# A change to a kernel

A Trainium2 kernel in Tile for eight cores. Each change is traced through the code before it is run; then its result is given, and at the end why.

## The inputs

From the reference program:

~~~python
kernel_name = 'mk_adj_resnorm_d4_adj_r2_1aa055'
~~~

The reference program's inputs, by name, type and shape, before any split over the cores:

~~~text
x: bfloat16 [8, 1024, 128]
adj: bfloat16 [8, 1024, 1024]
nodemask: bfloat16 [8, 1024]
L0_gnn_Wq: bfloat16 [128, 128]
L0_gnn_Wk: bfloat16 [128, 128]
L0_gnn_Wv: bfloat16 [128, 128]
L0_gnn_Wo: bfloat16 [128, 128]
L0_gnn_bo: bfloat16 [128]
L1_gnn_W_w: bfloat16 [128, 128]
L1_gnn_W_b: bfloat16 [128]
L1_gnn_a_w: bfloat16 [256]
L1_gnn_a_b: bfloat16 [1]
L2_gnn_W: bfloat16 [128, 128]
L2_gnn_bW: bfloat16 [128]
L2_gnn_wai: bfloat16 [1, 128]
L2_gnn_bai: bfloat16 [1]
L2_gnn_waj: bfloat16 [1, 128]
L2_gnn_baj: bfloat16 [1]
L3_gnn_W: bfloat16 [128, 128]
L3_gnn_b: bfloat16 [128]
~~~

## The kernel

This version passes the check below. Lines that stand in the diff are not repeated here, as marked.

~~~python
# ... lines 1 to 6 stand in the diff
ACT = mybir.ActivationFunctionType
OP = mybir.AluOpType
PSUM = bass.MemoryType.PSUM
EPS = 1e-5
def input_shard_spec():
    ax = ("core_a", "core_b", "hbm")
    return {
        "x": (ax, None, None),
        "adj": (ax, None, None),
        "nodemask": (ax, None),
    }
def kernel(tc, ins, outs):
    nc = tc.nc
    out = outs[0]
    NB = 8
    pe, dve, act, pool = nc.tensor, nc.vector, nc.scalar, nc.gpsimd
    QBS = [(0, 1), (1, 2), (3, 2), (5, 2), (7, 1)]
    with contextlib.ExitStack() as es:
        cst = es.enter_context(tc.tile_pool(name="cst", bufs=1))
# ... lines 26 to 33 stand in the diff
        ms.enter_context(tc.manual_schedule())
        x_nat = big.tile([128, NB, 128], BF, name="x_nat")
        nc.sync.dma_start(x_nat[:], ins["x"][0, :, :].rearrange("(p b) f -> p b f", b=NB))
        wn = [big.tile([128, 128], BF, name=f"wn{i}") for i in range(7)]
        wnames = ["L0_gnn_Wq", "L0_gnn_Wk", "L0_gnn_Wv", "L0_gnn_Wo", "L1_gnn_W_w", "L2_gnn_W", "L3_gnn_W"]
        act.dma_start(wn[1][:], ins[wnames[1]][:, :])
        act.dma_start(wn[0][:], ins[wnames[0]][:, :])
# ... lines 41 to 46 stand in the diff
            t = big.tile([128, nb, 1024], BF, name=f"an{b0}")
            nc.sync.dma_start(t[:], av[:, b0:b0 + nb, :])
            for i in range(nb):
                an[b0 + i] = t[:, i, :]
        nc.sync.dma_start(wn[2][:], ins[wnames[2]][:, :])
        for b0, nb in [(1, 2), (3, 2), (5, 3)]:
            t = big.tile([128, nb, 1024], BF, name=f"an{b0}")
            nc.sync.dma_start(t[:], av[:, b0:b0 + nb, :])
            for i in range(nb):
                an[b0 + i] = t[:, i, :]
        for i in range(3, 7):
            nc.sync.dma_start(wn[i][:], ins[wnames[i]][:, :])
        cols = cst.tile([128, 8], BF, name="cols")
        nc.sync.dma_start(cols[:, 0:1], ins["L1_gnn_a_w"][128:256].unsqueeze(1))
        nc.sync.dma_start(cols[:, 1:2], ins["L2_gnn_wai"][0, :].unsqueeze(1))
        nc.sync.dma_start(cols[:, 2:3], ins["L2_gnn_waj"][0, :].unsqueeze(1))
        nc.sync.dma_start(cols[:, 3:4], ins["L2_gnn_bW"][:].unsqueeze(1))
        nc.sync.dma_start(cols[:, 4:5], ins["L2_gnn_bai"][:].partition_broadcast(128))
        nc.sync.dma_start(cols[:, 5:6], ins["L2_gnn_baj"][:].partition_broadcast(128))
# ... lines 66 to 71 stand in the diff
        dve.memset(ones1[:], 1.0)
        epst = cst.tile([128, 2], F32, name="epst")
        dve.memset(epst[:, 0:1], EPS)
        dve.memset(epst[:, 1:2], 1.0 + 1e-8)
        hmb = cst.tile([128, 8, 128], BF, name="hmb")
        hm = cst.tile([128, 8], F32, name="hm")
        dve.memset(hm[:], 1.0)
        pool.affine_select(out=hm[:], in_=hm[:], pattern=[[-16, 8]], compare_op=OP.is_ge, fill=0.0, base=0, channel_multiplier=1)
        pool.affine_select(out=hm[:], in_=hm[:], pattern=[[16, 8]], compare_op=OP.is_ge, fill=0.0, base=15, channel_multiplier=-1)
        dve.tensor_copy(hmb[:], hm[:].unsqueeze(2).to_broadcast([128, 8, 128]))
        xT = [big.tile([128, 512], BF, name=f"xT{i}") for i in range(2)]
        wT = [big.tile([128, 132], BF, name=f"wT{i}") for i in range(7)]
        wqk = big.tile([128, 2, 128], BF, name="wqk")
        kT = [big.tile([128, 512], BF, name=f"kT{i}") for i in range(2)]
        qm = [big.tile([128, 8, 128 * nb], BF, name=f"qm{i}") for i, (b0, nb) in enumerate(QBS)]
        vp = [big.tile([128, 4, 8, 17], BF, name=f"vp{i}") for i in range(2)]
# ... lines 88 to 99 stand in the diff
            return xT[b // 4][:, (b % 4) * 128:(b % 4 + 1) * 128]
        def kTb(b):
            return kT[b // 4][:, (b % 4) * 128:(b % 4 + 1) * 128]
        psS = tc.alloc_tile_pool(name="psS", bufs=3, space=PSUM)
        pw = psM.tile([128, 2, 128], BF, name="pw", tag="m")
        tr(pw[:, 0, :], wn[1][:])
        tr(pw[:, 1, :], wn[0][:])
        px0 = psA.tile([128, 4, 128], BF, name="px0", tag="acc")
# ... lines 108 to 125 stand in the diff
            for c in range(8):
                tr(pt[:, c, :], an[b][:, c:1024:8])
            yield
            dst = AT[:, :, b * 128:(b + 1) * 128]
            dve.tensor_copy(dst, pt[:])
            dve.tensor_scalar(WT[:, :, b * 128:(b + 1) * 128], dst, 1e-6, None, op0=OP.add)
            pool.tensor_scalar(MT[:, :, b * 128:(b + 1) * 128], dst, 0.0, None, op0=OP.is_gt)
            yield
        def q_block(qi):
            b0, nb = QBS[qi]
            pq = psM.tile([128, 256], F32, name="pq", tag="m")
            for i in range(nb):
                pe.matmul(pq[:, i * 128:(i + 1) * 128], lhsT=wqk[:, 1, :], rhs=xTb(b0 + i), start=True, stop=True)
            yield
            qs = wk.tile([128, 256], BF, name="qs", tag="qs")
            dve.tensor_copy(qs[:, 0:128 * nb], pq[:, 0:128 * nb])
            for h in range(8):
                dve.tensor_scalar(qm[qi][:, h, :], qs[:, 0:128 * nb], hm[:, h:h + 1], None, op0=OP.mult)
            yield
        def k_half1():
            pk = psM.tile([128, 512], F32, name="pk", tag="m")
            pe.matmul(pk[:], lhsT=wqk[:, 0, :], rhs=xT[1][:], start=True, stop=True)
            dve.tensor_copy(kT[1][:], pk[:])
            yield
        def v_half(hf):
            if hf == 0:
                pw = psM.tile([128, 128], BF, name="pw", tag="m")
                tr(pw[:], wn[2][:])
                dve.tensor_copy(wT[2][:, 0:128], pw[:])
                yield
            pool.memset(vp[hf][:, :, :, 16:17], 1.0)
            pv = psM.tile([128, 4, 128], F32, name="pv", tag="m")
            for b in range(4):
                pe.matmul(pv[:, b, :], lhsT=xT[hf][:, b * 128:(b + 1) * 128], rhs=wT[2][:, 0:128], start=True, stop=True)
            dve.tensor_copy(vp[hf][:, :, :, 0:16], pv[:].rearrange("p b (h d) -> p b h d", d=16))
            yield
        wai_bc = cst.tile([128, 128], BF, name="wai_bc")
        bw_bc = cst.tile([128, 128], BF, name="bw_bc")
# ... lines 164 to 223 stand in the diff
        def post0(qi, acc):
            b0, nb = QBS[qi]
            bs = slice(b0, b0 + nb)
            r = sm.tile([128, 2, 8], F32, name="r", tag="r")
            dve.reciprocal(r[:, 0:nb, :], acc[:, 0:nb, :, 16])
            at = wk.tile([128, 2, 8, 16], BF, name="at", tag="at")
            dve.tensor_tensor(
                out=at[:, 0:nb].rearrange("p a h d -> p (a h) d"), in0=acc[:, 0:nb, :, 0:16].rearrange("p a h d -> p (a h) d"),
                in1=r[:, 0:nb].rearrange("p a h -> p (a h)").unsqueeze(2).to_broadcast([128, nb * 8, 16]), op=OP.mult)
            yield
            pt2 = psM.tile([128, 2, 128], BF, name="pt2", tag="m")
            for i in range(nb):
                tr(pt2[:, i, :], at[:, i, :, :].rearrange("p h d -> p (h d)"))
            atT = wk.tile([128, 2, 128], BF, name="atT", tag="atT")
            dve.tensor_copy(atT[:, 0:nb], pt2[:, 0:nb])
# ... lines 239 to 246 stand in the diff
                tr(pt3[:, i, :], y1[:, b0 + i, :])
            yT = wk.tile([128, 2, 128], BF, name="yT", tag="yT")
            dve.tensor_copy(yT[:, 0:nb], pt3[:, 0:nb])
            mv = sm.tile([128, 2, 2], F32, name="mv", tag="mv")
            for i in range(nb):
                dve.bn_stats(out=st1[:, b0 + i, :], in_=y1[:, b0 + i, :])
            for i in range(nb):
                dve.bn_aggr(out=mv[:, i, :], in_=st1[:, b0 + i, :])
# ... lines 255 to 261 stand in the diff
                dve.tensor_copy(hs[:, bs, :], ph[:, 0:nb])
                src = hs[:, bs, :]
            else:
                src = ph
            yield
            for i in range(nb):
                act.activation(ef[:, b0 + i:b0 + i + 1], src[:, i, 128:129], ACT.Exp, scale=rs1[:, b0 + i:b0 + i + 1])
            yield
            for i in range(nb):
                b = b0 + i
                dve.tensor_scalar(g1[:, b, 0:128], src[:, i, 0:128], rs1[:, b:b + 1], ef[:, b:b + 1], op0=OP.mult, op1=OP.mult)
            pool.tensor_copy(g1[:, bs, 128], ef[:, bs])
# ... lines 274 to 280 stand in the diff
                yield from g
        units = []
        for qi, (b0, nb) in enumerate(QBS):
            for kt in range(8):
                for g in range(nb):
                    units.append((qi, b0, nb, kt, g))
        NU = len(units)
        sc, pt_, accs = {}, {}, {}
        def emit_qk(u):
            qi, b0, nb, kt, g = units[u]
            nh = 8 // nb
            s = psS.tile([128, nh, 128 * nb], F32, name="s", tag="s")
            for w in range(2):
                hh = nh // 2
                pe.matmul(s[:, hh * w:hh * (w + 1), :], lhsT=kTb(kt), rhs=qm[qi][:, g * nh + hh * w:g * nh + hh * (w + 1), :], start=True, stop=True)
            sc[u] = s
        def emit_exp(u):
            qi, b0, nb, kt, g = units[u]
            nh = 8 // nb
# ... lines 300 to 311 stand in the diff
        def emit_av(u):
            qi, b0, nb, kt, g = units[u]
            nh = 8 // nb
            if kt == 0 and g == 0:
                accs[qi] = psA.tile([128, 2, 8, 17], F32, name="acc", tag="acc")
            acc = accs[qi]
            p = pt_.pop(u)
            for hh in range(nh):
                for i in range(nb):
                    pe.matmul(
# ... lines 322 to 339 stand in the diff
                    next(bg[0])
# ... lines 341 to 350 stand in the diff
                emit_exp(u)
            if u + 2 < NU:
                emit_qk(u + 2)
# ... lines 354 to 363 stand in the diff
                qi, b0, nb, kt, g = units[ua]
                if kt == 7 and g == nb - 1 and qi < len(QBS) - 1:
                    pg_ = post0(qi, accs[qi])
                    next(pg_)
# ... lines 368 to 454 stand in the diff
        ss3 = cst.tile([128, NB], F32, name="ss3")
        rs3 = cst.tile([128, NB], F32, name="rs3")
# ... lines 457 to 523 stand in the diff
~~~

## The check

Each version is built for the chip and then run in the instruction-level simulator with its race detector on. The run must end, and the outputs must be finite and agree with the reference within bounds. A version can fail by a data race, a semaphore race, a deadlock, NaN or inf, wrong values, a read of memory that it has not written, or a refusal by the build. The simulator fills memory that was never written with NaN and refuses most reads of bytes that still belong to an earlier tile. Tile gives a tile its slot at its first write; tiles of one tag take their slots in the order in which the code first writes them, while other ready work may be reordered; a deadlock over slots is found when the kernel is built.

## Change 1, to the kernel above

~~~diff
--- before.py
+++ after.py
@@ -1,6 +1,7 @@
 import contextlib
 import concourse.bass as bass
 from concourse import mybir
+from concourse.libnrt import PhysicalAddress, get_dma_mask_from_physical, logical_to_physical_core_id
 from concourse.masks import make_identity
 BF = mybir.dt.bfloat16
 F32 = mybir.dt.float32
@@ -26,8 +27,8 @@
         big = es.enter_context(tc.tile_pool(name="big", bufs=1))
         wk = es.enter_context(tc.tile_pool(name="wk", bufs=2))
         sm = es.enter_context(tc.tile_pool(name="sm", bufs=4))
-        ep = es.enter_context(tc.tile_pool(name="ep", bufs=6))
-        pp = es.enter_context(tc.tile_pool(name="pp", bufs=6))
+        ep = es.enter_context(tc.tile_pool(name="ep", bufs=8))
+        pp = es.enter_context(tc.tile_pool(name="pp", bufs=8))
         psM = es.enter_context(tc.tile_pool(name="psM", bufs=1, space=PSUM))
         psA = es.enter_context(tc.tile_pool(name="psA", bufs=1, space=PSUM))
         ms = contextlib.ExitStack()
@@ -41,6 +42,8 @@
         act.preload_act_table_set("natural_log_exp_and_others")
         ident = cst.tile([128, 128], BF, name="ident")
         make_identity(nc, ident[:])
+        cen = cst.tile([128, 128], BF, name="cen")
+        pool.tensor_scalar(cen[:], ident[:], 1.0 / 128.0, None, op0=OP.subtract)
         av = ins["adj"][0, :, :].rearrange("(p b) j -> p b j", b=NB)
         an = [None] * NB
         for b0, nb in [(0, 1)]:
@@ -66,6 +69,7 @@
         rows = cst.tile([1, 4, 128], BF, name="rows")
         for i, n in enumerate(["L0_gnn_bo", "L1_gnn_W_b", "L2_gnn_bW", "L3_gnn_b"]):
             nc.sync.dma_start(rows[:, i, :], ins[n][:].unsqueeze(0))
+        pid = nc.sync.partition_id()
         nmask = cst.tile([128, NB], BF, name="nmask")
         nc.sync.dma_start(nmask[:], ins["nodemask"][0, :].rearrange("(p b) -> p b", b=NB))
         ones1 = cst.tile([1, 128], BF, name="ones1")
@@ -88,12 +92,13 @@
         AT = big.tile([128, NB, 1024], BF, name="AT")
         WT = big.tile([128, NB, 1024], BF, name="WT")
         MT = big.tile([128, NB, 1024], BF, name="MT")
-        xb = big.tile([128, NB, 128], F32, name="xb")
         hs = big.tile([128, NB, 129], F32, name="hs")
         y1 = big.tile([128, NB, 128], BF, name="y1")
         x1b = big.tile([128, NB, 128], F32, name="x1b")
         g1 = big.tile([128, NB, 130], BF, name="g1")
-        bias_bc = cst.tile([128, 4, 128], F32, name="bias_bc")
+        bias_bc = cst.tile([128, 2, 128], F32, name="bias_bc")
+        wTa = big.tile([128, 4, 132], BF, name="wTa")
+        rowc = cst.tile([1, 3, 132], BF, name="rowc")
         def tr(ps_ap, in_ap):
             pe.transpose(ps_ap, in_ap, ident[:])
         def xTb(b):
@@ -108,18 +113,22 @@
         for b in range(4):
             tr(px0[:, b, :], x_nat[:, b, :])
         dve.tensor_copy(wqk[:], pw[:])
-        act.copy(xT[0][:], px0[:].rearrange("p b f -> p (b f)"))
+        dve.tensor_copy(xT[0][:, 0:128], px0[:, 0, :])
+        act.copy(xT[0][:, 128:512], px0[:, 1:4, :].rearrange("p b f -> p (b f)"))
+        pq = psM.tile([128, 128], F32, name="pq", tag="m")
+        pe.matmul(pq[:], lhsT=wqk[:, 1, :], rhs=xTb(0), start=True, stop=True)
+        pk = psS.tile([128, 512], F32, name="pk", tag="s")
+        pe.matmul(pk[:, 0:128], lhsT=wqk[:, 0, :], rhs=xTb(0), start=True, stop=True)
+        qs0 = wk.tile([128, 256], BF, name="qs0", tag="qs")
+        dve.tensor_copy(qs0[:, 0:128], pq[:])
+        act.copy(kT[0][:, 0:128], pk[:, 0:128])
+        for h in range(2):
+            dve.tensor_tensor(out=qm[0][:, 4 * h:4 * h + 4, :], in0=hmb[:, 4 * h:4 * h + 4, :], in1=qs0[:, 0:128].unsqueeze(1).to_broadcast([128, 4, 128]), op=OP.mult)
+        pe.matmul(pk[:, 128:512], lhsT=wqk[:, 0, :], rhs=xT[0][:, 128:512], start=True, stop=True)
+        act.copy(kT[0][:, 128:512], pk[:, 128:512])
         px1 = psS.tile([128, 4, 128], BF, name="px1", tag="s")
         for b in range(4):
             tr(px1[:, b, :], x_nat[:, 4 + b, :])
-        pq = psM.tile([128, 128], F32, name="pq", tag="m")
-        pe.matmul(pq[:], lhsT=wqk[:, 1, :], rhs=xTb(0), start=True, stop=True)
-        pk = psA.tile([128, 512], F32, name="pk", tag="acc")
-        pe.matmul(pk[:], lhsT=wqk[:, 0, :], rhs=xT[0][:], start=True, stop=True)
-        qs0 = wk.tile([128, 256], BF, name="qs0", tag="qs")
-        dve.tensor_copy(qs0[:, 0:128], pq[:])
-        act.copy(kT[0][:], pk[:])
-        dve.tensor_tensor(out=qm[0][:], in0=hmb[:], in1=qs0[:, 0:128].unsqueeze(1).to_broadcast([128, 8, 128]), op=OP.mult)
         dve.tensor_copy(xT[1][:], px1[:].rearrange("p b f -> p (b f)"))
         def at_block(b):
             pt = psM.tile([128, 8, 128], BF, name="pt", tag="m")
@@ -164,60 +173,46 @@
         wsum = cst.tile([128, 1], BF, name="wsum")
         va = cst.tile([128, 128], BF, name="va")
         cab = cst.tile([128, 2], F32, name="cab")
-        wms = cst.tile([128, 4], F32, name="wms")
-        def center_rows(dst, src, mcol):
-            dve.tensor_reduce(out=mcol, in_=src, axis=mybir.AxisListType.X, op=OP.add)
-            dve.tensor_scalar(mcol, mcol, 1.0 / 128.0, None, op0=OP.mult)
-            dve.tensor_scalar(dst, src, mcol, None, op0=OP.subtract)
-        def weights():
-            pb = psM.tile([128, 4, 128], F32, name="pb", tag="m")
-            pe.matmul(pb[:], lhsT=ones1[:], rhs=rows[:], start=True, stop=True)
-            yield
-            bsum = cst.tile([128, 4], F32, name="bsum")
-            for i in range(2):
-                center_rows(bias_bc[:, i, :], pb[:, i, :], bsum[:, i:i + 1])
-            dve.tensor_copy(bias_bc[:, 3, :], pb[:, 3, :])
-            dve.tensor_copy(zrow[:, 0:128], pb[0:1, 2, :])
-            yield
-            xs = cst.tile([128, NB], F32, name="xs")
-            dve.tensor_reduce(out=xs[:], in_=x_nat[:], axis=mybir.AxisListType.X, op=OP.add)
-            dve.tensor_scalar(xs[:], xs[:], 1.0 / 128.0, None, op0=OP.mult)
-            for b in range(NB):
-                pool.tensor_tensor(out=xb[:, b, :], in0=x_nat[:, b, :], in1=bias_bc[:, 0, :], op=OP.add)
-            for b in range(NB):
-                pool.tensor_scalar(xb[:, b, :], xb[:, b, :], xs[:, b:b + 1], None, op0=OP.subtract)
-            yield
-            pw2 = psM.tile([128, 4, 128], BF, name="pw2", tag="m")
+        def weights_a():
+            rsum = cst.tile([1, 3], F32, name="rsum")
+            dve.tensor_reduce(out=rsum[:], in_=rows[:, 0:3, :], axis=mybir.AxisListType.X, op=OP.add)
+            pool.tensor_scalar(rsum[:], rsum[:], 1.0 / 128.0, None, op0=OP.mult)
+            pool.memset(rowc[:], 0.0)
+            for i in range(3):
+                pool.tensor_scalar(rowc[:, i, 0:128], rows[:, i, :], rsum[:, i:i + 1], None, op0=OP.subtract)
+            yield
+            pw2 = psM.tile([128, 4, 128], F32, name="pw2", tag="m")
             for i in range(4):
-                tr(pw2[:, i, :], wn[3 + i][:])
-            yield
-            for i in range(3):
-                center_rows(wT[3 + i][:, 0:128], pw2[:, i, :], wms[:, i:i + 1])
-            dve.tensor_copy(wT[6][:, 0:128], pw2[:, 3, :])
-            yield
-            dve.tensor_copy(wai_bc[:], cols[:, 1:2].to_broadcast([128, 128]))
-            dve.tensor_copy(bw_bc[:], cols[:, 3:4].to_broadcast([128, 128]))
-            dve.tensor_tensor(out=wsum[:], in0=cols[:, 1:2], in1=cols[:, 2:3], op=OP.add)
+                pe.matmul(pw2[:, i, :], lhsT=wn[3 + i][:], rhs=(cen if i < 3 else ident)[:], start=True, stop=True)
+            yield
+            dve.tensor_copy(wTa[:, :, 0:128], pw2[:])
+            yield
+        def weights_b():
+            pb = psM.tile([128, 2, 128], F32, name="pb", tag="m")
+            pe.matmul(pb[:, 0, :], lhsT=ones1[:], rhs=rowc[:, 1, 0:128], start=True, stop=True)
+            pe.matmul(pb[:, 1, :], lhsT=ones1[:], rhs=rows[:, 3, :], start=True, stop=True)
+            yield
+            dve.tensor_copy(bias_bc[:], pb[:])
+            yield
+            pool.tensor_copy(wai_bc[:], cols[:, 1:2].to_broadcast([128, 128]))
+            pool.tensor_copy(bw_bc[:], cols[:, 3:4].to_broadcast([128, 128]))
+            pool.tensor_tensor(out=wsum[:], in0=cols[:, 1:2], in1=cols[:, 2:3], op=OP.add)
+            yield
+            yield
             pr = psM.tile([128, 136], F32, name="pr", tag="m")
             pe.matmul(pr[:, 132:133], lhsT=wn[4][:], rhs=cols[:, 0:1], start=True, stop=True)
             pe.matmul(pr[:, 133:134], lhsT=wn[5][:], rhs=cols[:, 2:3], start=True, stop=True)
             pe.matmul(pr[:, 0:128], lhsT=wn[5][:], rhs=wai_bc[:], start=True, stop=True)
             pe.matmul(pr[:, 128:129], lhsT=bw_bc[:], rhs=wsum[:], start=True, stop=True)
             yield
-            dve.tensor_copy(wT[4][:, 128:129], pr[:, 132:133])
-            dve.tensor_copy(wT[5][:, 128:129], pr[:, 133:134])
+            dve.tensor_copy(wTa[:, 1:3, 128], pr[:, 132:134])
             dve.tensor_copy(va[:], pr[:, 0:128])
-            dve.tensor_tensor(out=cab[:, 0:1], in0=cols[:, 4:5], in1=cols[:, 5:6], op=OP.add)
-            dve.tensor_tensor(out=cab[:, 0:1], in0=pr[:, 128:129], in1=cab[:, 0:1], op=OP.add)
-            dve.tensor_scalar(cab[:, 1:2], cab[:, 0:1], -0.8, None, op0=OP.mult)
-            zm = cst.tile([1, 1], F32, name="zm")
-            dve.tensor_reduce(out=zm[:], in_=zrow[:, 0:128], axis=mybir.AxisListType.X, op=OP.add)
-            dve.tensor_scalar(zm[:], zm[:], 1.0 / 128.0, None, op0=OP.mult)
-            dve.tensor_scalar(zrow[:, 0:128], zrow[:, 0:128], zm[:], None, op0=OP.subtract)
-            dve.memset(zrow[:, 128:129], 0.0)
+            dve.tensor_copy(cab[:, 0:1], pr[:, 128:129])
+            pool.tensor_tensor(out=cab[:, 1:2], in0=cols[:, 4:5], in1=cols[:, 5:6], op=OP.add)
+            pool.tensor_tensor(out=cab[:, 1:2], in0=cab[:, 1:2], in1=cab[:, 0:1], op=OP.add)
+            pool.tensor_scalar(cab[:, 1:2], cab[:, 1:2], -0.8, None, op0=OP.mult)
             pool.memset(g1[:, :, 129:130], 1.0)
             yield
-        zrow = cst.tile([1, 132], BF, name="zrow")
         st1 = cst.tile([128, NB, 6], F32, name="st1")
         rs1 = cst.tile([128, NB], F32, name="rs1")
         ef = cst.tile([128, NB], F32, name="ef")
@@ -239,8 +234,10 @@
             yield
             po = psM.tile([128, 2, 128], F32, name="po", tag="m")
             for i in range(nb):
-                pe.matmul(po[:, i, :], lhsT=atT[:, i, :], rhs=wT[3][:, 0:128], start=True, stop=True)
-            dve.tensor_tensor(out=y1[:, bs, :], in0=po[:, 0:nb], in1=xb[:, bs, :], op=OP.add)
+                pe.matmul(po[:, i, :], lhsT=xTb(b0 + i), rhs=cen[:], start=True, stop=False)
+                pe.matmul(po[:, i, :], lhsT=ones1[:], rhs=rowc[:, 0, 0:128], start=False, stop=False)
+                pe.matmul(po[:, i, :], lhsT=atT[:, i, :], rhs=wTa[:, 0, 0:128], start=False, stop=True)
+            dve.tensor_copy(y1[:, bs, :], po[:, 0:nb])
             yield
             pt3 = psM.tile([128, 2, 128], BF, name="pt3", tag="m")
             for i in range(nb):
@@ -255,7 +252,7 @@
             yield
             ph = psM.tile([128, 2, 129], F32, name="ph", tag="m")
             for i in range(nb):
-                pe.matmul(ph[:, i, :], lhsT=yT[:, i, :], rhs=wT[4][:, 0:129], start=True, stop=True)
+                pe.matmul(ph[:, i, :], lhsT=yT[:, i, :], rhs=wTa[:, 1, 0:129], start=True, stop=True)
             act.activation(rs1[:, bs], mv[:, 0:nb, 1], ACT.Ln, bias=epst[:, 0:1])
             act.activation(rs1[:, bs], rs1[:, bs], ACT.Exp, scale=-0.5)
             if qi < len(QBS) - 1:
@@ -274,7 +271,7 @@
             for i in range(nb):
                 b = b0 + i
                 pool.tensor_scalar(x1b[:, b, :], y1[:, b, :], rs1[:, b:b + 1], None, op0=OP.mult)
-                pool.tensor_tensor(out=x1b[:, b, :], in0=x1b[:, b, :], in1=bias_bc[:, 1, :], op=OP.add)
+                pool.tensor_tensor(out=x1b[:, b, :], in0=x1b[:, b, :], in1=bias_bc[:, 0, :], op=OP.add)
             yield
         def chain(*gens):
             for g in gens:
@@ -300,12 +297,12 @@
             e = ep.tile([128, nh, 128 * nb], BF, name="e", tag="e")
             act.activation(e[:], sc.pop(u)[:], ACT.Exp, scale=0.25)
             pt_[u] = e
-        def emit_wt(u):
+        def emit_wt(u, eng):
             qi, b0, nb, kt, g = units[u]
             nh = 8 // nb
             e = pt_[u]
             p = pp.tile([128, nh, 128 * nb], BF, name="p", tag="p")
-            dve.tensor_tensor(
+            eng.tensor_tensor(
                 out=p[:], in0=e[:],
                 in1=WT[:, kt, b0 * 128:(b0 + nb) * 128].unsqueeze(1).to_broadcast([128, nh, 128 * nb]), op=OP.mult)
             pt_[u] = p
@@ -322,18 +319,10 @@
                         acc[:, i, g * nh + hh, :], lhsT=p[:, hh, i * 128:(i + 1) * 128],
                         rhs=vp[kt // 4][:, kt % 4, g * nh + hh, :],
                         start=(kt == 0 and g == 0 and hh == 0 and i == 0), stop=(kt == 7), skip_group_check=True)
-        bg = []
-        bg.append(at_block(0))
-        bg.append(k_half1())
-        bg.append(v_half(0))
-        bg.append(v_half(1))
-        bg.append(q_block(1))
-        bg.append(at_block(1))
-        bg.append(at_block(2))
-        bg.append(weights())
-        more = {8: [lambda: q_block(2), lambda: at_block(3), lambda: at_block(4)],
-                24: [lambda: q_block(3), lambda: at_block(5), lambda: at_block(6)],
-                40: [lambda: q_block(4), lambda: at_block(7)]}
+        bg = [at_block(0), k_half1(), v_half(0), v_half(1), q_block(1), at_block(1), at_block(2)]
+        more = {9: [weights_a, lambda: q_block(2), lambda: at_block(3), lambda: at_block(4), weights_b],
+                25: [lambda: q_block(3), lambda: at_block(5), lambda: at_block(6)],
+                41: [lambda: q_block(4), lambda: at_block(7)]}
         def step_bg():
             while bg:
                 try:
@@ -341,10 +330,10 @@
                     return
                 except StopIteration:
                     bg.pop(0)
-        WLAG, ALAG = 0, 3
+        ALAG = 4
         emit_qk(0)
+        step_bg()
         emit_qk(1)
-        step_bg()
         step_bg()
         for u in range(NU + ALAG):
             if u < NU:
@@ -354,10 +343,10 @@
             if u in more:
                 bg.extend(f() for f in more[u])
             step_bg()
-            if u < 8:
+            if u < 7:
                 step_bg()
             if 0 <= u - 1 < NU:
-                emit_wt(u - 1)
+                emit_wt(u - 1, pool if (u % 5 == 3 and 8 < u < NU - 4) else dve)
             if 0 <= u - ALAG < NU:
                 ua = u - ALAG
                 emit_av(ua)
@@ -368,87 +357,96 @@
                     bg.insert(1 if bg else 0, pg_)
         while bg:
             step_bg()
+        ms.close()
         psS.release()
         psL = es.enter_context(tc.tile_pool(name="psL", bufs=1, space=PSUM))
-        pa = [psL.tile([128, 2, 130], F32, name=f"pa{g}", tag=f"pa{g}") for g in range(4)]
-        def agg(pa, c, w, lhs, rhs):
+        ini = cst.tile([1, 2, 130], BF, name="ini")
+        dve.memset(ini[:], 0.0)
+        dve.memset(ini[:, :, 128:129], 1e-30)
+        def new_acc(name, init):
+            t = [psL.tile([128, 2, 130], F32, name=f"{name}{g}", tag=f"pa{g}") for g in range(4)]
+            for g in range(4):
+                pe.matmul(t[g][:], lhsT=ones1[:], rhs=init, start=True, stop=False, skip_group_check=True)
+            return t
+        def agg(pa, c, w, lhs, rhs, stop):
             for b in range(8):
-                pe.matmul(pa[b // 2][:, b % 2, 0:w], lhsT=lhs[:, c, b * 128:(b + 1) * 128], rhs=rhs,
-                          start=(c == 0 and b % 2 == 0), stop=(c == 7), skip_group_check=True)
-        last = post0(len(QBS) - 1, accs[len(QBS) - 1])
-        for c in range(7):
-            next(last, None)
-            agg(pa, c, 130, AT, g1[:, c, :])
-        for _ in last:
+                pe.matmul(pa[b // 2][:, b % 2, 0:w], lhsT=lhs(c, b), rhs=rhs, start=False, stop=stop, skip_group_check=True)
+        zin = cst.tile([1, 2, 130], BF, name="zin")
+        dve.memset(zin[:], 0.0)
+        def ATb(c, b):
+            return AT[:, c, b * 128:(b + 1) * 128]
+        pa = new_acc("pa", zin[:])
+        for _ in post0(len(QBS) - 1, accs[len(QBS) - 1]):
             pass
-        agg(pa, 7, 130, AT, g1[:, 7, :])
+        for c in range(8):
+            agg(pa, c, 130, ATb, g1[:, c, :], c == 7)
         x2 = big.tile([128, NB, 128], BF, name="x2")
         y2 = big.tile([128, NB, 128], BF, name="y2")
         g2 = big.tile([128, NB, 130], BF, name="g2")
         dis = cst.tile([128, NB], F32, name="dis")
-        G = [big.tile([128, 512], BF, name=f"G{i}") for i in range(2)]
+        G = big.tile([128, 1024], BF, name="G")
         Fp = cst.tile([128, NB], F32, name="Fp")
         H = cst.tile([128, NB], F32, name="H")
         rd1 = cst.tile([128, NB], F32, name="rd1")
         ss2 = cst.tile([128, NB], F32, name="ss2")
         rs2 = cst.tile([128, NB], F32, name="rs2")
         db = big.tile([128, NB, 128], F32, name="db")
-        junk = wk.tile([128, 128], BF, name="junk", tag="junk")
-        def post1a(g):
-            for i in range(2):
-                b = 2 * g + i
-                dve.reciprocal(rd1[:, b:b + 1], pa[g][:, i, 128:129])
-                dve.scalar_tensor_tensor(out=y2[:, b, :], in0=pa[g][:, i, 0:128], scalar=rd1[:, b:b + 1], in1=x1b[:, b, :], op0=OP.mult, op1=OP.add)
-                act.activation(junk[:], y2[:, b, :], ACT.Square, accum_out=ss2[:, b:b + 1])
+        x2T = big.tile([128, NB, 128], BF, name="x2T")
+        def square(src, acc_):
+            junk = wk.tile([128, 128], BF, name="junk", tag="junk", bufs=4)
+            act.activation(junk[:], src, ACT.Square, accum_out=acc_)
+        for g in range(4):
             bs = slice(2 * g, 2 * g + 2)
-            act.activation(dis[:, bs], pa[g][:, :, 129], ACT.Ln, bias=epst[:, 1:2])
+            dve.reciprocal(rd1[:, bs], pa[g][:, :, 128])
+            for b in (2 * g, 2 * g + 1):
+                dve.scalar_tensor_tensor(out=y2[:, b, :], in0=pa[g][:, b % 2, 0:128], scalar=rd1[:, b:b + 1], in1=x1b[:, b, :], op0=OP.mult, op1=OP.add)
+                square(y2[:, b, :], ss2[:, b:b + 1])
             act.activation(rs2[:, bs], ss2[:, bs], ACT.Ln, scale=1.0 / 128.0, bias=epst[:, 0:1])
             act.activation(rs2[:, bs], rs2[:, bs], ACT.Exp, scale=-0.5)
-            act.activation(dis[:, bs], dis[:, bs], ACT.Exp, scale=-0.5)
-        def post1b(g):
-            for i in range(2):
-                b = 2 * g + i
+            for b in (2 * g, 2 * g + 1):
                 dve.tensor_scalar(x2[:, b, :], y2[:, b, :], rs2[:, b:b + 1], None, op0=OP.mult)
             pt = psL.tile([128, 2, 128], BF, name="pt", tag=f"x{g % 2}")
             for i in range(2):
                 tr(pt[:, i, :], x2[:, 2 * g + i, :])
-            x2T = wk.tile([128, 2, 128], BF, name="x2T", tag="x2T")
-            dve.tensor_copy(x2T[:], pt[:])
-            pz = psM.tile([128, 512], F32, name="pz", tag="m")
-            pg = psA.tile([128, 256], F32, name="pg", tag="acc")
-            pe.matmul(pg[:], lhsT=va[:], rhs=x2T[:].rearrange("p a b -> p (a b)"), start=True, stop=True)
-            act.activation(G[g // 2][:, (g % 2) * 256:(g % 2 + 1) * 256], pg[:], ACT.Exp, scale=-0.8, bias=cab[:, 1:2])
+            dve.tensor_copy(x2T[:, bs, :], pt[:])
+            if g % 2:
+                pg = psA.tile([128, 512], F32, name="pg", tag="acc")
+                pe.matmul(pg[:], lhsT=va[:], rhs=x2T[:, 2 * g - 2:2 * g + 2, :], start=True, stop=True)
+                act.activation(G[:, (g // 2) * 512:(g // 2 + 1) * 512], pg[:], ACT.Exp, scale=-0.8, bias=cab[:, 1:2])
+            pz = psM.tile([128, 2, 129], F32, name="pz", tag="m")
             for i in range(2):
-                pe.matmul(pz[:, i * 129:i * 129 + 129], lhsT=x2T[:, i, :], rhs=wT[5][:, 0:129], start=(i == 0), stop=False, skip_group_check=True)
-                pe.matmul(pz[:, i * 129:i * 129 + 129], lhsT=ones1[:], rhs=zrow[:, 0:129], start=False, stop=True, skip_group_check=True)
+                pe.matmul(pz[:, i, :], lhsT=ones1[:], rhs=rowc[:, 2, 0:129], start=True, stop=False)
+                pe.matmul(pz[:, i, :], lhsT=x2T[:, 2 * g + i, :], rhs=wTa[:, 2, 0:129], start=False, stop=True)
+            act.activation(Fp[:, bs], pz[:, :, 128], ACT.Exp, scale=0.2)
+            act.activation(H[:, bs], pz[:, :, 128], ACT.Exp, scale=0.8)
+            act.activation(g2[:, 2 * g, 0:128], pz[:, 0, 0:128], ACT.Copy, scale=Fp[:, 2 * g:2 * g + 1])
+            dve.tensor_scalar(g2[:, 2 * g + 1, 0:128], pz[:, 1, 0:128], Fp[:, 2 * g + 1:2 * g + 2], None, op0=OP.mult)
+            pool.tensor_copy(g2[:, bs, 128], Fp[:, bs])
+        nH = cst.tile([128, NB], F32, name="nH")
+        g2h = big.tile([128, NB, 130], BF, name="g2h")
+        RELU = {1: pool, 2: dve, 4: pool, 5: dve, 7: dve}
+        for c in RELU:
+            pool.tensor_scalar(nH[:, c:c + 1], H[:, c:c + 1], -1.0, None, op0=OP.mult)
+        for c in RELU:
+            pool.tensor_scalar(g2h[:, c, 0:129], g2[:, c, 0:129], H[:, c:c + 1], None, op0=OP.mult)
+        pa2 = new_acc("pb", ini[:])
+        for c in range(8):
+            t2 = ep.tile([128, 1024], BF, name="t2", tag="e")
+            if c in RELU:
+                act.activation(t2[:], G[:], ACT.Relu, bias=nH[:, c:c + 1])
+            else:
+                dve.tensor_scalar(t2[:], G[:], H[:, c:c + 1], None, op0=OP.max)
+            p2 = pp.tile([128, 1024], BF, name="p2", tag="p")
+            RELU.get(c, dve).tensor_tensor(out=p2[:], in0=t2[:], in1=MT[:, c, :], op=OP.mult)
+            if c in RELU:
+                agg(pa2, c, 129, lambda c, b: MT[:, c, b * 128:(b + 1) * 128], g2h[:, c, 0:129], False)
+            agg(pa2, c, 129, lambda c, b: p2[:, b * 128:(b + 1) * 128], g2[:, c, 0:129], c == 7)
+        for g in range(4):
             bs = slice(2 * g, 2 * g + 2)
-            act.activation(Fp[:, bs], pz[:, 128:258:129], ACT.Exp, scale=0.2)
-            act.activation(H[:, bs], pz[:, 128:258:129], ACT.Exp, scale=0.8)
-            for i in range(2):
-                b = 2 * g + i
-                act.activation(g2[:, b, 0:128], pz[:, i * 129:i * 129 + 128], ACT.Copy, scale=Fp[:, b:b + 1])
-            pool.tensor_copy(g2[:, bs, 128], Fp[:, bs])
-        post1a(0)
-        post1a(1)
-        post1b(0)
-        post1a(2)
-        post1b(1)
-        post1a(3)
-        post1b(2)
-        post1b(3)
+            act.activation(dis[:, bs], pa[g][:, :, 129], ACT.Ln, bias=epst[:, 1:2])
+        act.activation(dis[:], dis[:], ACT.Exp, scale=-0.5)
         for b in range(NB):
-            pool.tensor_scalar(db[:, b, :], bias_bc[:, 3, :], dis[:, b:b + 1], None, op0=OP.mult)
-        pa2 = [psL.tile([128, 2, 130], F32, name=f"pb{g}", tag=f"pa{g}") for g in range(4)]
-        for hf in range(2):
-            for c in range(8):
-                t2 = wk.tile([128, 512], BF, name="t2", tag="t2", bufs=4)
-                dve.tensor_scalar(t2[:], G[hf][:], H[:, c:c + 1], None, op0=OP.max)
-                p2 = wk.tile([128, 512], BF, name="p2", tag="p2", bufs=4)
-                dve.tensor_tensor(out=p2[:], in0=t2[:], in1=MT[:, c, hf * 512:(hf + 1) * 512], op=OP.mult)
-                for i in range(4):
-                    b = hf * 4 + i
-                    pe.matmul(pa2[b // 2][:, b % 2, 0:129], lhsT=p2[:, i * 128:(i + 1) * 128], rhs=g2[:, c, 0:129],
-                              start=(c == 0 and b % 2 == 0), stop=(c == 7), skip_group_check=True)
+            pool.tensor_scalar(db[:, b, :], bias_bc[:, 1, :], dis[:, b:b + 1], None, op0=OP.mult)
         x3 = big.tile([128, NB, 128], BF, name="x3")
         y3 = big.tile([128, NB, 128], BF, name="y3")
         g3 = big.tile([128, NB, 128], BF, name="g3")
@@ -457,67 +455,63 @@
         rd3 = cst.tile([128, NB], F32, name="rd3")
         dr3 = cst.tile([128, NB], F32, name="dr3")
         mdis = cst.tile([128, NB], F32, name="mdis")
-        dve.tensor_tensor(out=mdis[:], in0=dis[:], in1=nmask[:], op=OP.mult)
-        def post2(g):
+        y3T = big.tile([128, NB, 128], BF, name="y3T")
+        pool.tensor_tensor(out=mdis[:], in0=dis[:], in1=nmask[:], op=OP.mult)
+        for g in range(4):
             bs = slice(2 * g, 2 * g + 2)
-            dve.tensor_scalar(rd3[:, bs], pa2[g][:, :, 128], 1e-30, None, op0=OP.max)
-            dve.reciprocal(rd3[:, bs], rd3[:, bs])
-            for i in range(2):
-                b = 2 * g + i
-                dve.scalar_tensor_tensor(out=y3[:, b, :], in0=pa2[g][:, i, 0:128], scalar=rd3[:, b:b + 1], in1=x2[:, b, :], op0=OP.mult, op1=OP.add)
-                act.activation(junk[:], y3[:, b, :], ACT.Square, accum_out=ss3[:, b:b + 1])
+            dve.reciprocal(rd3[:, bs], pa2[g][:, :, 128])
+            for b in (2 * g, 2 * g + 1):
+                dve.scalar_tensor_tensor(out=y3[:, b, :], in0=pa2[g][:, b % 2, 0:128], scalar=rd3[:, b:b + 1], in1=x2[:, b, :], op0=OP.mult, op1=OP.add)
+                square(y3[:, b, :], ss3[:, b:b + 1])
             pt = psL.tile([128, 2, 128], BF, name="pt", tag=f"x{g % 2}")
             for i in range(2):
                 tr(pt[:, i, :], y3[:, 2 * g + i, :])
-            y3T = wk.tile([128, 2, 128], BF, name="y3T", tag="x2T")
-            dve.tensor_copy(y3T[:], pt[:])
+            act.copy(y3T[:, bs, :], pt[:])
             act.activation(rs3[:, bs], ss3[:, bs], ACT.Ln, scale=1.0 / 128.0, bias=epst[:, 0:1])
             act.activation(rs3[:, bs], rs3[:, bs], ACT.Exp, scale=-0.5)
             pz = (psM if g % 2 else psA).tile([128, 2, 128], F32, name="pz", tag="m" if g % 2 else "acc")
             for i in range(2):
-                pe.matmul(pz[:, i, :], lhsT=y3T[:, i, :], rhs=wT[6][:, 0:128], start=True, stop=True)
-            pool.tensor_tensor(out=dr3[:, bs], in0=dis[:, bs], in1=rs3[:, bs], op=OP.mult)
-            for i in range(2):
-                b = 2 * g + i
-                dve.scalar_tensor_tensor(out=g3[:, b, :], in0=pz[:, i, :], scalar=dr3[:, b:b + 1], in1=db[:, b, :], op0=OP.mult, op1=OP.add)
+                pe.matmul(pz[:, i, :], lhsT=y3T[:, 2 * g + i, :], rhs=wTa[:, 3, 0:128], start=True, stop=True)
+            dve.tensor_tensor(out=dr3[:, bs], in0=dis[:, bs], in1=rs3[:, bs], op=OP.mult)
+            for b in (2 * g, 2 * g + 1):
+                dve.scalar_tensor_tensor(out=g3[:, b, :], in0=pz[:, b % 2, :], scalar=dr3[:, b:b + 1], in1=db[:, b, :], op0=OP.mult, op1=OP.add)
                 pool.tensor_scalar(x3[:, b, :], y3[:, b, :], rs3[:, b:b + 1], None, op0=OP.mult)
-        for g in range(4):
-            post2(g)
-        pa3 = [psL.tile([128, 2, 130], F32, name=f"pc{g}", tag=f"pa{g}") for g in range(4)]
-        for c in range(7):
-            agg(pa3, c, 128, AT, g3[:, c, :])
-        x4 = big.tile([128, NB, 128], BF, name="x4")
-        y4 = big.tile([128, NB, 128], F32, name="y4")
+        x4 = [big.tile([128, 2, 128], BF, name=f"x4{g}") for g in range(4)]
+        ev = [big.tile([128, 7, 256], BF, name=f"ev{g}") for g in range(4)]
+        ov = out[:, :, :].rearrange("r (p b) f -> p r (b f)", b=NB)
+        y4 = big.tile([128, NB, 128], BF, name="y4")
         st4 = cst.tile([128, NB, 6], F32, name="st4")
         mv4 = cst.tile([128, NB, 2], F32, name="mv4")
         rs4 = cst.tile([128, NB], F32, name="rs4")
-        for b in range(8):
-            pe.matmul(pa3[b // 2][:, b % 2, 0:128], lhsT=AT[:, 7, b * 128:(b + 1) * 128], rhs=g3[:, 7, :], start=False, stop=False, skip_group_check=True)
-            pe.matmul(pa3[b // 2][:, b % 2, 0:128], lhsT=ident[:], rhs=g3[:, b, :], start=False, stop=True, skip_group_check=True)
-        def post3a(g):
-            for i in range(2):
-                b = 2 * g + i
-                rl = wk.tile([128, 128], F32, name="rl", tag="rl", bufs=4)
-                act.activation(rl[:], pa3[g][:, i, 0:128], ACT.Relu, scale=mdis[:, b:b + 1])
-                dve.tensor_tensor(out=y4[:, b, :], in0=rl[:], in1=x3[:, b, :], op=OP.add)
-                dve.bn_stats(out=st4[:, b, :], in_=y4[:, b, :])
-                dve.bn_aggr(out=mv4[:, b, :], in_=st4[:, b, :])
-            bs = slice(2 * g, 2 * g + 2)
-            act.activation(rs4[:, bs], mv4[:, bs, 1], ACT.Ln, bias=epst[:, 0:1])
-            act.activation(rs4[:, bs], rs4[:, bs], ACT.Exp, scale=-0.5)
-        def post3b(g):
-            for i in range(2):
-                b = 2 * g + i
-                dve.tensor_scalar(x4[:, b, :], y4[:, b, :], mv4[:, b, 0:1], rs4[:, b:b + 1], op0=OP.subtract, op1=OP.mult)
-        post3a(0)
-        for g in range(1, 4):
-            post3a(g)
-            post3b(g - 1)
-        post3b(3)
-        ms.close()
-        every = big.tile([128, 8, NB * 128], BF, name="every")
-        with tc.collective(replica_groups=[list(range(8))], shared_outs=[every[:]], sems=1) as cc:
-            (recv,) = cc.sems
-            inc = cc.remote_dma_broadcast_einops(every[:], x4[:].rearrange("p b f -> p (b f)"), remote_sem=recv, repeat="R p f -> S p R f")
-            cc.wait_inc(recv, inc, acquire=[every[:]])
-        nc.sync.dma_start(out[:, :, :].rearrange("r (p b) f -> p r (b f)", b=NB), every[:])
+        with tc.collective(replica_groups=[list(range(8))], shared_outs=[e[:] for e in ev], sems=4) as cc:
+            pa3 = new_acc("pc", zin[:])
+            for c in range(8):
+                agg(pa3, c, 128, ATb, g3[:, c, :], False)
+                pe.matmul(pa3[c // 2][:, c % 2, 0:128], lhsT=ident[:], rhs=g3[:, c, :], start=False, stop=(c == 7), skip_group_check=True)
+            for g in range(4):
+                bs = slice(2 * g, 2 * g + 2)
+                for b in (2 * g, 2 * g + 1):
+                    rl = wk.tile([128, 128], BF, name="rl", tag="rl", bufs=4)
+                    act.activation(rl[:], pa3[g][:, b % 2, 0:128], ACT.Relu, scale=mdis[:, b:b + 1])
+                    dve.tensor_tensor(out=y4[:, b, :], in0=rl[:], in1=x3[:, b, :], op=OP.add)
+                    dve.bn_stats(out=st4[:, b, :], in_=y4[:, b, :])
+                    dve.bn_aggr(out=mv4[:, b, :], in_=st4[:, b, :])
+                act.activation(rs4[:, bs], mv4[:, bs, 1], ACT.Ln, bias=epst[:, 0:1])
+                act.activation(rs4[:, bs], rs4[:, bs], ACT.Exp, scale=-0.5)
+                for b in (2 * g, 2 * g + 1):
+                    dve.tensor_scalar(x4[g][:, b % 2, :], y4[:, b, :], mv4[:, b, 0:1], rs4[:, b:b + 1], op0=OP.subtract, op1=OP.mult)
+                for arm in tc.SwitchCoreId([mybir.EngineType.Pool], n=128):
+                    rank = arm.logical % 8
+                    phys = [logical_to_physical_core_id(arm.logical - rank + q, arm.node_id_4, trn_type="TRN2") for q in range(8)]
+                    masks = [get_dma_mask_from_physical(phys[q], phys[0]) for q in range(8)]
+                    if rank:
+                        pa_ = PhysicalAddress.from_phys(phys[0])
+                        cc.remote_dma(ev[g][:, rank - 1, :], x4[g][:].rearrange("p b f -> p (b f)"), remote_sem=cc.sems[g],
+                                      pid=pa_.pnc, routing_id=pa_.rid, dma_engine_mask=masks[rank])
+                    else:
+                        if g == 0:
+                            cc.wait_entry_barrier(synchronizes=[])
+                        cc.wait_inc(cc.sems[g], sum(bin(m).count("1") for m in masks[1:]), acquire=[ev[g][:]])
+                with tc.If(pid == 0):
+                    nc.sync.dma_start(ov[:, 0, g * 256:(g + 1) * 256], x4[g][:].rearrange("p b f -> p (b f)"))
+                    nc.sync.dma_start(ov[:, 1:8, g * 256:(g + 1) * 256], ev[g][:])
~~~

### Trace

1. The diff, hunk by hunk.
- Imports: physical-address helpers.
- Pools: `ep` and `pp` go from 6 to 8 buffers, tags "e" and "p".
- `cen` is new: identity minus 1/128, written by `pool`.
- `pid` is new, read on the sync engine.
- `xb` goes, `bias_bc` shrinks to [128, 2, 128], and `wTa` [128, 4, 132] and `rowc` [1, 3, 132] appear.
- Prologue: `pk` moves from psA "acc" to psS "s", and kT[0] and qm[0] are made in pieces.
- `weights` splits into `weights_a` and `weights_b`.
- `post0`: `po` gets three matmuls per block, `ph` reads `wTa[:, 1, 0:129]`, and x1b adds `bias_bc[:, 0, :]`.
- `emit_wt` takes an engine.
- `bg`, `more` (9, 25, 41), `ALAG` 4 and the double-step range (u < 7) change.
- Tail: `ms.close()` moves up, seeded accumulators, `G` as one tile, the ReLU split, and sends to core 0 under four semaphores.

2. Prologue slots. The PSUM tags are "m" in psM (one slot), "s" in psS (three) and "acc" in psA (one, here only for px0). Order on "m": pw, pq, then at_block's pt. pw is last read by `dve.tensor_copy(wqk[:], pw[:])`, traced before pq's first write. Order on "s": pk, px1, s of unit 0, s of unit 1. The fourth needs a free slot, for which pk's will do, last read by `act.copy(kT[0][:, 128:512], pk[:, 128:512])`, which needs only `wqk` and `xT[0]`. No later tile is needed to free an earlier one, so no cycle shows here.

3. PSUM space. An s tile is [128, nh, 128*nb] F32: 1024 words, 4 KiB, two banks. Three make six banks, and with psM and psA one each the total is eight. `pw2` as F32 [128, 4, 128] is 2 KiB, one bank. It fits.

4. Accumulation flags in `po`. For i=0 the three matmuls go start, middle, stop; then i=1 starts in the same bank. The Trainium skill's PSUM page says a first matmul clears the has_written bits, not the data, over the whole bank. Group 0 is complete by then, since matmuls run in program order on this engine, so its sums stay.

5. Operands. `pool.tensor_scalar(cen[:], ident[:], ...)` is SBUF to SBUF. `rowc`, `rsum`, `wai_bc` and `cab` work on `pool` also stays in SBUF: the PSUM value `pr[:, 128:129]` is first copied by `dve` into `cab[:, 0:1]`. GpSimd touches no PSUM.

6. Which background step runs when? The yields are: at_block 2, k_half1 1, v_half(0) 2, v_half(1) 1, q_block 2. The initial list totals 2+1+2+1+2+2+2 = 12. Two steps run before the loop, so at_block(0) has written WT's first block before `emit_wt(0)` at u=1. u=0 gives k_half1 and the first part of v_half(0). u=1 gives its second part and v_half(1). u=2 gives q_block(1), u=3 at_block(1), u=4 at_block(2). kT[1] is first read by `emit_qk(4)` at u=2, vp[0] by `emit_av(0)` at u=4, and qm[1] by `emit_qk(8)` at u=6. All are written earlier. At u=5 the list empties.

7. The split weights are next. At u=9, `more[9]` makes `bg` = [weights_a, q_block(2), at_block(3), at_block(4), weights_b]. From u=7 only one step runs per trip. weights_a has three yields: u=9 makes `rowc`, u=10 makes `pw2`, and u=11 runs `dve.tensor_copy(wTa[:, :, 0:128], pw2[:])` and stops at its third yield.

8. When does post0(0) enter? Block 0 has nb=1, so units 0 to 7 are kt 0 to 7. `emit_av(7)` runs at u = 7 + 4 = 11. There `kt == 7 and g == nb - 1` holds, `next(pg_)` runs the first part, and `bg.insert(1 if bg else 0, pg_)` places it behind weights_a, which is still bg[0]. The list is now [weights_a, post0(0), q_block(2), at_block(3), at_block(4), weights_b].

9. Are the `po` inputs ready? At u=12 weights_a ends and is popped, and post0(0) takes up the `pt2` part. The next trip traces `po`, which reads `cen`, `ones1`, `rowc[:, 0, 0:128]` and `wTa[:, 0, 0:128]`. weights_a wrote the last two by u=11. That read closes.

10. Is column 128 of `wTa[:, 1, :]` written before `ph` reads it? The read is `pe.matmul(ph[:, i, :], lhsT=yT[:, i, :], rhs=wTa[:, 1, 0:129], ...)`. The copy in step 7 covers columns 0 to 127 only. Column 128 is written by `dve.tensor_copy(wTa[:, 1:3, 128], pr[:, 132:134])`, inside weights_b, and no printed line clears `wTa`. `step_bg` always advances bg[0] until it is exhausted, so post0(0) runs to its end, about u=15 for `ph` and a few trips more for x1b. q_block(2), at_block(3) and at_block(4) follow with two steps each, and only then does weights_b start, around u=25. The read is therefore traced some ten trips before its write. A later write gives an earlier read no value; it can only be ordered after it. The suspicion stands.

11. Is the column used? `hs` copies `ph[:, 0:nb]` with all 129 columns, and `act.activation(ef[...], src[:, i, 128:129], ACT.Exp, ...)` reads it. `ef` then scales `g1`, block 0 of the first aggregation, which feeds every output row.

12. A second read of the same kind: `pool.tensor_tensor(out=x1b[:, b, :], in0=x1b[:, b, :], in1=bias_bc[:, 0, :], op=OP.add)` in post0(0). The only write printed is `dve.tensor_copy(bias_bc[:], pb[:])` in weights_b. Here the whole tile has had no first write when it is read, so it does not even have a slot yet. In the earlier code `weights()` was the last of the initial list: 12 + 7 = 19 steps, the 19th at u=8, before any post0. The move to u=9 behind at_block(4) lost that.

13. Could a post0 insertion or hidden lines rescue this? The loop, `bg`, `more`, `step_bg` and the insert line are all printed. Lines 239 to 246 and 255 to 261 stand in the diff, and none writes `wTa` or `bias_bc`.

14. The remaining places, briefly. `emit_wt` on `pool` (u=13, 18, ...) multiplies SBUF operands, which is legal. `new_acc` opens each bank with one start matmul over 260 columns, and later matmuls use start=False, so nothing clears the sums. The sends write disjoint rows `ev[g][:, rank - 1, :]`, each g has its own semaphore, and rank 0 waits for the sum of the mask bits. How many increments each send makes lies in the builder.

15. Weighing. The reads in steps 10 and 12 are certain on every schedule, since program order itself puts the reads first. They come in the first post0, long before the tail. The bytes are unwritten, the second in a tile with no write at all, so the forecast is a read of memory never written. NaN in the output would be its consequence if the read were let through.

Verdict before the run: it reads memory that it has not written, or goes out of bounds (chance of passing: 4 in 100).

### Result

The version read memory that it had not written, or went out of bounds.

~~~text
concourse.bass_interp.WorkerFailure: Worker process crashed during simulation: 1 (exit code 1), 2 (exit code 1), 3 (exit code 1), 4 (exit code 1), 5 (exit code 1), 6 (exit code 1), 7 (exit code 1), 8 (exit code 1)
Worker 1 raised RuntimeError: Attempt to read data for sbuf tensor wTa_206 (id: 48) accessed memory that's partially uninitialized
(The other workers' errors are in this exception's `raised`, and on stderr.)
~~~

## Trying a fix

Step 10 found this fault: the tensor `wTa` of the message is read through column 128 by `ph` before `weights_b` writes that column. Step 12's `bias_bc` read is the same slip. Both generators must finish before `post0(0)`, with `q_block(2)` on time; the idle trips from u=5 allow that.

~~~diff
--- before.py
+++ after.py
@@ -321,5 +321,5 @@
                         start=(kt == 0 and g == 0 and hh == 0 and i == 0), stop=(kt == 7), skip_group_check=True)
         bg = [at_block(0), k_half1(), v_half(0), v_half(1), q_block(1), at_block(1), at_block(2)]
-        more = {9: [weights_a, lambda: q_block(2), lambda: at_block(3), lambda: at_block(4), weights_b],
+        more = {5: [weights_a, weights_b, lambda: q_block(2), lambda: at_block(3), lambda: at_block(4)],
                 25: [lambda: q_block(3), lambda: at_block(5), lambda: at_block(6)],
                 41: [lambda: q_block(4), lambda: at_block(7)]}
~~~

From u=5 the steps per trip are 2, 2, 1, 1, 1, 1, 1: nine, exactly the three of `weights_a` and six of `weights_b`. At u=11 `weights_b` is still `bg[0]`, so `post0(0)` enters behind it. `q_block(2)` still runs at u=18 and 19, before `emit_qk(24)` at u=22. Pool sizes do not change. What remains is the tail, which the first fault hid: the reused `pa` slots and the sends. Chance of passing: 82 in 100.

The patched version passed the check.

The run confirms that both reads now follow their writes; the patched version was not run on a chip. "Both generators must finish before `post0(0)`" is too strong: column 128 is needed before `ph` at u=15, `bias_bc` before x1b at u=17. The patch cures the fault and gives up the late place of `weights_b` and the later start of `weights_a`. Appending both to the initial `bg` list would give the same trips.

## Why change 1 failed

For most reads, these two included, bytes must be written before they are read, and a write later in program order cannot feed an earlier read; this is the stated check's rule. Before the change, the last place of `weights()` in the initial list, finished at u=8, protected these reads, since post0(0) entered at u=10.

A chip would be harmed too (not run): by the code, `ef` would be the exponential of a scaled product of `yT` with leftover SBUF bytes.

The trace in hindsight. The forecast was right. Step 10 decided it, resting on the insertion in step 8. Step 10's counts are loose: `weights_b` "around u=25" starts at u=24, and "some ten trips before its write" is fourteen, u=15 against u=29. Step 12's 19 steps, ending at u=8 in the older kernel, recount correctly. The second unwritten read it named, `bias_bc` at u=17 against u=25, is real in the code but not in the message; the patched version lacks it. The result shows that no unseen line fills column 128. Step 14 rightly left the send counts to the builder; the later passing run bears on them only in the simulator.

To carry over. When work queued as generators is split or reordered, count steps trip by trip, insertions included, and check that everything a read covers is written earlier in program order, column by column where several generators fill one tile.
